# Causal masking of the row-maximum pass in the softmax attention phase, moved from the Tensor engine to the Vector engine

A Trainium2 kernel in raw Bass, reviewed for correctness before it was run.

## The reference

~~~python
import numpy as np
import jax
import jax.numpy as jnp
def _softmax(x, axis=-1):
    return jax.nn.softmax(x, axis=axis)
def _gelu(x):
    return jax.nn.gelu(x, approximate=True)
def _silu(x):
    return jax.nn.silu(x)
def _sigmoid(x):
    return jax.nn.sigmoid(x)
def _layernorm(x, axis=-1, eps=1e-05):
    m = jnp.mean(x, axis=axis, keepdims=True)
    v = jnp.var(x, axis=axis, keepdims=True)
    return (x - m) / jnp.sqrt(v + eps)
def _scatter_add(tgt, idx, src, axis=0):
    return tgt.at[idx].add(src)
def _segment_sum(src, seg, n):
    return jax.ops.segment_sum(src, seg, n)
kernel_name = 'mk_decoder_postln_d1_seqx_r4_4b5d56'
def setup_inputs(seed: int=0):
    np.random.seed(seed)
    _w = jnp.asarray
    def _rec_inputs():
        import jax
        import jax.numpy as jnp
        _rk = jax.random.key(seed)
        x = 7.22e-05 + 1 * jax.random.normal(jax.random.fold_in(_rk, 1), (4, 1024, 256), jnp.float32)
        _lenS = 1024 - jax.random.randint(jax.random.fold_in(_rk, 7), (4,), 0, max(1, 1024 // 4) + 1, jnp.int32)
        _lenS2 = 154 - jax.random.randint(jax.random.fold_in(_rk, 8), (4,), 0, max(1, 154 // 4) + 1, jnp.int32)
        _ctx_1024P = jax.random.normal(jax.random.fold_in(_rk, 11), (4, 16, 256), jnp.float32)
        _ctx_1024c = jax.random.dirichlet(jax.random.fold_in(_rk, 511), 0.3 * jnp.ones((16,), jnp.float32), (4, 154))
        _ctx_1024t = jnp.einsum('bsk,bkd->bsd', _ctx_1024c, _ctx_1024P)
        _ctx_1024t = _ctx_1024t * jax.lax.rsqrt(jnp.mean(jnp.square(_ctx_1024t)) + 1e-12) * 0.953939
        ctx_1024 = 0.000227908 + 0.99994 * (_ctx_1024t + 0.3 * jax.random.normal(jax.random.fold_in(_rk, 611), (4, 154, 256), jnp.float32))
        return (x, ctx_1024)
    x, ctx_1024 = _rec_inputs()
    def _L0_attn_setup():
        import jax, jax.numpy as jnp
        import numpy as np
        import math
        N_HEAD = 16
        EPS = 1e-06
        def _phi(x, omega):
            m = omega.shape[1]
            proj = jnp.einsum('bhtd,dm->bhtm', x, omega)
            norm_sq_half = 0.5 * jnp.sum(x * x, axis=-1, keepdims=True)
            return jnp.exp(proj - norm_sq_half) / math.sqrt(m)
        key = jax.random.key(seed)
        ks = jax.random.split(key, 4)
        B, T, C = (2, 256, 256)
        d_h, m = (C // N_HEAD, 128)
        x = jax.random.normal(ks[0], (B, T, C), dtype=jnp.float32)
        W_attn = jax.random.normal(ks[1], (C, 3 * C), dtype=jnp.float32) * (1.0 / math.sqrt(C))
        b_attn = jnp.zeros((3 * C,), dtype=jnp.float32)
        W_proj = jax.random.normal(ks[2], (C, C), dtype=jnp.float32) * (1.0 / math.sqrt(C))
        b_proj = jnp.zeros((C,), dtype=jnp.float32)
        omega = jax.random.normal(ks[3], (d_h, m), dtype=jnp.float32)
        return {'x': x, 'W_attn': W_attn, 'b_attn': b_attn, 'W_proj': W_proj, 'b_proj': b_proj, 'omega': omega}
    _L0_attn_all = _L0_attn_setup()
    _L0_attn_in = {k: v for k, v in _L0_attn_all.items() if k in ('W_attn', 'b_attn', 'W_proj', 'b_proj', 'omega')}
    del _L0_attn_all
    def _L0_xattn_setup():
        import jax, jax.numpy as jnp
        import numpy as np
        EMBED_DIM = 256
        N_HEAD = 16
        HEAD_DIM = EMBED_DIM // N_HEAD
        key = jax.random.key(seed)
        k1, k2, k3, k4, k5, k6 = jax.random.split(key, 6)
        B, T, MEM = (4, 512, 64)
        x = jax.random.normal(k1, (B, T, EMBED_DIM), dtype=jnp.float32)
        ext_mem = jax.random.normal(k2, (B, MEM, EMBED_DIM), dtype=jnp.float32)
        W_attn = jax.random.normal(k3, (EMBED_DIM, 3 * EMBED_DIM), dtype=jnp.float32) / np.sqrt(EMBED_DIM)
        b_attn = jax.random.normal(k4, (3 * EMBED_DIM,), dtype=jnp.float32) * 0.02
        W_proj = jax.random.normal(k5, (EMBED_DIM, EMBED_DIM), dtype=jnp.float32) / np.sqrt(EMBED_DIM)
        b_proj = jax.random.normal(k6, (EMBED_DIM,), dtype=jnp.float32) * 0.02
        return {'x': x, 'ext_mem': ext_mem, 'W_attn': W_attn, 'b_attn': b_attn, 'W_proj': W_proj, 'b_proj': b_proj}
    _L0_xattn_all = _L0_xattn_setup()
    _L0_xattn_in = {k: v for k, v in _L0_xattn_all.items() if k in ('W_attn', 'b_attn', 'W_proj', 'b_proj')}
    del _L0_xattn_all
    def _L0_ffn_setup():
        import jax, jax.numpy as jnp
        import numpy as np
        B, S, H = (1, 512, 256)
        E, K = (16, 4)
        G, TG = (4, 2)
        I_MOE = 128
        N_SH = 2
        SCALE = 2.5
        def _mlp(x, gw, uw, dw):
            return jax.nn.silu(x @ gw.T) * (x @ uw.T) @ dw.T
        def _route(x2d, router_weight, e_bias):
            T = x2d.shape[0]
            scores = jax.nn.sigmoid(x2d @ router_weight.T)
            sc = scores + e_bias[None, :]
            group_scores = jnp.sum(jax.lax.top_k(sc.reshape(T, G, E // G), 2)[0], axis=-1)
            _, gidx = jax.lax.top_k(group_scores, TG)
            gmask = jnp.zeros((T, G), sc.dtype).at[jnp.arange(T)[:, None], gidx].set(1.0)
            smask = jnp.repeat(gmask, E // G, axis=1)
            masked = jnp.where(smask > 0, sc, 0.0)
            _, tidx = jax.lax.top_k(masked, K)
            tw = jnp.take_along_axis(scores, tidx, axis=1)
            tw = tw / (jnp.sum(tw, axis=-1, keepdims=True) + 1e-20)
            tw = tw * SCALE
            return (tidx, tw)
        def _moe_forward(hidden_states, router_weight, e_bias, gate_w, up_w, down_w, sh_gate_w, sh_up_w, sh_down_w):
            orig_shape = hidden_states.shape
            x = hidden_states.reshape(-1, H)
            T = x.shape[0]
            tidx, tw = _route(x, router_weight, e_bias)
            g = jnp.einsum('th,eih->tei', x, gate_w)
            u = jnp.einsum('th,eih->tei', x, up_w)
            h = jax.nn.silu(g) * u
            yo = jnp.einsum('tei,ehi->teh', h, down_w)
            combine = jnp.zeros((T, E), tw.dtype).at[jnp.arange(T)[:, None], tidx].add(tw)
            routed = jnp.einsum('te,teh->th', combine, yo)
            shared = _mlp(hidden_states.reshape(-1, H), sh_gate_w, sh_up_w, sh_down_w)
            return (routed + shared).reshape(orig_shape)
        key = jax.random.key(seed)
        ks = jax.random.split(key, 9)
        s = 0.02
        return {'hidden_states': jax.random.normal(ks[0], (B, S, H), jnp.float32), 'router_weight': jax.random.normal(ks[1], (E, H), jnp.float32) * s, 'e_bias': jnp.zeros((E,), jnp.float32), 'gate_w': jax.random.normal(ks[2], (E, I_MOE, H), jnp.float32) * s, 'up_w': jax.random.normal(ks[3], (E, I_MOE, H), jnp.float32) * s, 'down_w': jax.random.normal(ks[4], (E, H, I_MOE), jnp.float32) * s, 'sh_gate_w': jax.random.normal(ks[5], (N_SH * I_MOE, H), jnp.float32) * s, 'sh_up_w': jax.random.normal(ks[6], (N_SH * I_MOE, H), jnp.float32) * s, 'sh_down_w': jax.random.normal(ks[7], (H, N_SH * I_MOE), jnp.float32) * s}
    _L0_ffn_all = _L0_ffn_setup()
    _L0_ffn_in = {k: v for k, v in _L0_ffn_all.items() if k in ('router_weight', 'e_bias', 'gate_w', 'up_w', 'down_w', 'sh_gate_w', 'sh_up_w', 'sh_down_w')}
    del _L0_ffn_all
    return {'x': x, 'ctx_1024': ctx_1024, 'L0_attn_W_attn': _L0_attn_in['W_attn'], 'L0_attn_b_attn': _L0_attn_in['b_attn'], 'L0_attn_W_proj': _L0_attn_in['W_proj'], 'L0_attn_b_proj': _L0_attn_in['b_proj'], 'L0_attn_omega': _L0_attn_in['omega'], 'L0_xattn_W_attn': _L0_xattn_in['W_attn'], 'L0_xattn_b_attn': _L0_xattn_in['b_attn'], 'L0_xattn_W_proj': _L0_xattn_in['W_proj'], 'L0_xattn_b_proj': _L0_xattn_in['b_proj'], 'L0_ffn_router_weight': _L0_ffn_in['router_weight'], 'L0_ffn_e_bias': _L0_ffn_in['e_bias'], 'L0_ffn_gate_w': _L0_ffn_in['gate_w'], 'L0_ffn_up_w': _L0_ffn_in['up_w'], 'L0_ffn_down_w': _L0_ffn_in['down_w'], 'L0_ffn_sh_gate_w': _L0_ffn_in['sh_gate_w'], 'L0_ffn_sh_up_w': _L0_ffn_in['sh_up_w'], 'L0_ffn_sh_down_w': _L0_ffn_in['sh_down_w']}
def reference(x, ctx_1024, L0_attn_W_attn, L0_attn_b_attn, L0_attn_W_proj, L0_attn_b_proj, L0_attn_omega, L0_xattn_W_attn, L0_xattn_b_attn, L0_xattn_W_proj, L0_xattn_b_proj, L0_ffn_router_weight, L0_ffn_e_bias, L0_ffn_gate_w, L0_ffn_up_w, L0_ffn_down_w, L0_ffn_sh_gate_w, L0_ffn_sh_up_w, L0_ffn_sh_down_w):
    import jax
    import jax.numpy as jnp
    def _L0_attn_ref(x, W_attn, b_attn, W_proj, b_proj, omega):
        import jax, jax.numpy as jnp
        import numpy as np
        import math
        N_HEAD = 16
        EPS = 1e-06
        def _phi(x, omega):
            m = omega.shape[1]
            proj = jnp.einsum('bhtd,dm->bhtm', x, omega)
            norm_sq_half = 0.5 * jnp.sum(x * x, axis=-1, keepdims=True)
            return jnp.exp(proj - norm_sq_half) / math.sqrt(m)
        B, T, C = x.shape
        nh = N_HEAD
        d_h = C // nh
        qkv = x @ W_attn + b_attn
        q, k, v = jnp.split(qkv, 3, axis=-1)
        q = q.reshape(B, T, nh, d_h).transpose(0, 2, 1, 3)
        k = k.reshape(B, T, nh, d_h).transpose(0, 2, 1, 3)
        v = v.reshape(B, T, nh, d_h).transpose(0, 2, 1, 3)
        scale = 1.0 / math.sqrt(d_h)
        q = q * scale
        k = k * scale
        phi_q = _phi(q, omega)
        phi_k = _phi(k, omega)
        kv = phi_k[..., :, None] * v[..., None, :]
        S = jnp.cumsum(kv, axis=2)
        Z = jnp.cumsum(phi_k, axis=2)
        num = jnp.einsum('bhtm,bhtmd->bhtd', phi_q, S)
        den = jnp.einsum('bhtm,bhtm->bht', phi_q, Z)[..., None] + EPS
        y = num / den
        y = y.transpose(0, 2, 1, 3).reshape(B, T, C)
        return y @ W_proj + b_proj
    def _L0_xattn_ref(x, ext_mem, W_attn, b_attn, W_proj, b_proj):
        import jax, jax.numpy as jnp
        import numpy as np
        EMBED_DIM = 256
        N_HEAD = 16
        HEAD_DIM = EMBED_DIM // N_HEAD
        B, T, C = x.shape
        qkv = x @ W_attn + b_attn
        q, k, v = jnp.split(qkv, 3, axis=2)
        to_heads = lambda t: t.reshape(B, -1, N_HEAD, HEAD_DIM).transpose(0, 2, 1, 3)
        q, k, v = (to_heads(q), to_heads(k), to_heads(v))
        mem_k = to_heads(ext_mem)
        k = jnp.concatenate([mem_k, k], axis=2)
        v = jnp.concatenate([mem_k, v], axis=2)
        mem_len = k.shape[2] - T
        att = jnp.einsum('bhtd,bhsd->bhts', q, k) * (1.0 / np.sqrt(HEAD_DIM))
        causal = jnp.tril(jnp.ones((T, T), dtype=bool))
        full_mask = jnp.concatenate([jnp.ones((T, mem_len), dtype=bool), causal], axis=1)
        att = jnp.where(full_mask[None, None], att, -jnp.inf)
        att = jax.nn.softmax(att, axis=-1)
        y = jnp.einsum('bhts,bhsd->bhtd', att, v)
        y = y.transpose(0, 2, 1, 3).reshape(B, T, C)
        return y @ W_proj + b_proj
    def _L0_ffn_ref(hidden_states, router_weight, e_bias, gate_w, up_w, down_w, sh_gate_w, sh_up_w, sh_down_w):
        import jax, jax.numpy as jnp
        import numpy as np
        B, S, H = (1, 512, 256)
        E, K = (16, 4)
        G, TG = (4, 2)
        I_MOE = 128
        N_SH = 2
        SCALE = 2.5
        def _mlp(x, gw, uw, dw):
            return jax.nn.silu(x @ gw.T) * (x @ uw.T) @ dw.T
        def _route(x2d, router_weight, e_bias):
            T = x2d.shape[0]
            scores = jax.nn.sigmoid(x2d @ router_weight.T)
            sc = scores + e_bias[None, :]
            group_scores = jnp.sum(jax.lax.top_k(sc.reshape(T, G, E // G), 2)[0], axis=-1)
            _, gidx = jax.lax.top_k(group_scores, TG)
            gmask = jnp.zeros((T, G), sc.dtype).at[jnp.arange(T)[:, None], gidx].set(1.0)
            smask = jnp.repeat(gmask, E // G, axis=1)
            masked = jnp.where(smask > 0, sc, 0.0)
            _, tidx = jax.lax.top_k(masked, K)
            tw = jnp.take_along_axis(scores, tidx, axis=1)
            tw = tw / (jnp.sum(tw, axis=-1, keepdims=True) + 1e-20)
            tw = tw * SCALE
            return (tidx, tw)
        def _moe_forward(hidden_states, router_weight, e_bias, gate_w, up_w, down_w, sh_gate_w, sh_up_w, sh_down_w):
            orig_shape = hidden_states.shape
            x = hidden_states.reshape(-1, H)
            T = x.shape[0]
            tidx, tw = _route(x, router_weight, e_bias)
            g = jnp.einsum('th,eih->tei', x, gate_w)
            u = jnp.einsum('th,eih->tei', x, up_w)
            h = jax.nn.silu(g) * u
            yo = jnp.einsum('tei,ehi->teh', h, down_w)
            combine = jnp.zeros((T, E), tw.dtype).at[jnp.arange(T)[:, None], tidx].add(tw)
            routed = jnp.einsum('te,teh->th', combine, yo)
            shared = _mlp(hidden_states.reshape(-1, H), sh_gate_w, sh_up_w, sh_down_w)
            return (routed + shared).reshape(orig_shape)
        return _moe_forward(hidden_states, router_weight, e_bias, gate_w, up_w, down_w, sh_gate_w, sh_up_w, sh_down_w)
    x = _layernorm(x + _L0_attn_ref(x, L0_attn_W_attn, L0_attn_b_attn, L0_attn_W_proj, L0_attn_b_proj, L0_attn_omega), axis=-1)
    x = _layernorm(x + _L0_xattn_ref(x, ctx_1024, L0_xattn_W_attn, L0_xattn_b_attn, L0_xattn_W_proj, L0_xattn_b_proj), axis=-1)
    x = _layernorm(x + _L0_ffn_ref(x, L0_ffn_router_weight, L0_ffn_e_bias, L0_ffn_gate_w, L0_ffn_up_w, L0_ffn_down_w, L0_ffn_sh_gate_w, L0_ffn_sh_up_w, L0_ffn_sh_down_w), axis=-1)
    return x
_drawn_inputs = setup_inputs
def setup_inputs(seed=0):
    import zlib
    import numpy as np
    out = dict(_drawn_inputs(seed))
    spreads = {'L0_attn_b_attn': (0.0, 0.1), 'L0_attn_b_proj': (0.0, 0.1), 'L0_ffn_e_bias': (0.0, 0.489)}
    factors = {'L0_attn_omega': 2.992,
     'L0_xattn_b_attn': 3.822,
     'L0_xattn_b_proj': 2.794,
     'L0_ffn_router_weight': 8.0,
     'L0_ffn_gate_w': 3.823,
     'L0_ffn_up_w': 3.754,
     'L0_ffn_down_w': 3.775,
     'L0_ffn_sh_gate_w': 3.394,
     'L0_ffn_sh_up_w': 3.361,
     'L0_ffn_sh_down_w': 3.374}
    for name, (base, spread) in spreads.items():
        noise = np.random.default_rng([zlib.crc32(name.encode()), seed]).standard_normal(out[name].shape)
        drawn = base * np.exp(spread * noise) if base else spread * noise
        out[name] = jnp.asarray(drawn.astype(out[name].dtype))
    for name, factor in factors.items():
        out[name] = (out[name] * factor).astype(out[name].dtype)
    return out
~~~

## The kernel before

This version passed the check below.

Parts that the change does not touch are left out, as marked.

~~~python
from contextlib import ExitStack
import concourse.bass as bass
from concourse import mybir
F32 = mybir.dt.float32
BF16 = mybir.dt.bfloat16
F32R = mybir.dt.float32r
ALU = mybir.AluOpType
ACT = mybir.ActivationFunctionType
AX = mybir.AxisListType
B, T, C = 4, 1024, 256
HEADS, HD = 16, 16
FEAT = 128
MEM = 154
EXPERTS, SHARED, INNER = 16, 2, 128
ALL_EXPERTS = EXPERTS + SHARED
TOPK, GROUPS, TOP_GROUPS, ROUTE_SCALE = 4, 4, 2, 2.5
LN_EPS = 1e-5
DEN_EPS = 1e-6
P = 128
TILE = 512
HALVES = T // TILE
CT = C // P
TB = TILE // P
QUADS = HEADS // 4
NQ = B * QUADS
BLOCKS = T // P
V1 = HD + 1
VW = 4 * V1
PARTS = 3
LEFT = ((0, 3, 0, 1), (3, 2, 1, 1), (5, 1, 2, 1))
RIGHT = ((0, 3, 0, 3), (3, 2, 0, 2), (5, 1, 0, 1))
SIX = 6
STACK = SIX * HD
STACK1 = STACK + PARTS
START = 1
BIG = 3.0e38
MEMR = MEM - P
MEMW = P + 32
class Phase:
# ... lines 40 to 49 left out
    def sb(self, name, shape, dt=F32):
        return self.ctx.enter_context(self.nc.sbuf_tensor(f"{self.name}_{name}", shape, dt))
    def ps(self, name, shape, dt=F32):
        return self.ctx.enter_context(self.nc.psum_tensor(f"{self.name}_{name}", shape, dt))
    def sem(self, name):
        self.held.append(self.nc.alloc_semaphore(f"{self.name}_{name}"))
        return self.held[-1]
    def chain_sem(self):
        self.held.append(self.nc.alloc_semaphore(f"{self.name}_chain"))
# ... lines 59 to 78 left out
QUAD_ROWS = 4 * HD
def load_stack(eng, dst, parts, quad, order, sem):
    for first, count, part, n in order:
        src = parts[part:part + n, bass.ds(quad * QUAD_ROWS, QUAD_ROWS)].rearrange("r (d h) t -> r d (h t)", d=HD)
        if n < count:
            src = src.broadcast_to([count, *src.shape[1:]])
        eng.dma_start(dst[first * HD:(first + count) * HD].rearrange("p h t -> p (h t)"), src).then_inc(sem, 16)
def three_passes(nc, out, left, right, start, stop):
    nc.tensor.matmul(out, left[0], right[1], start=start, stop=False)
    nc.tensor.matmul(out, left[1], right[0], start=False, stop=False)
    return nc.tensor.matmul(out, left[0], right[0], start=False, stop=stop)
def project(nc, io):
    xT, w_d, bT_d, bv_d, v_out = io["xT1"], io["w1"], io["bT1"], io["bv1"], io["v"]
    out = (io["q_parts"], io["k_parts"])
    NS = 2 * CT
# ... lines 94 to 292 left out
def linear_attention(nc, io):
    SLOTS = QUADS
    ROUNDS = NQ // SLOTS
    with Phase(nc, "la") as ph:
# ... lines 297 to 321 left out
        LOADS = 9
        N_CONST = 5
# ... lines 324 to 329 left out
        def _(sp):
            ph.start(sp)
            for first, count, part, n in RIGHT:
                src = io["omega_parts"][part:part + n]
                sp.dma_start(omega[first * HD:(first + count) * HD, :], src).then_inc(consts_in, 16)
            sp.dma_start(cap[:, :, :], io["cap"]).then_inc(consts_in, 16)
            sp.dma_start(ident[:, :], io["ident"]).then_inc(consts_in, 16)
            def load(kk, pr):
                heads = bass.ds(kk * HEADS + pr * 4, 4)
                for side, (dst, stored_parts) in enumerate(((q[pr], io["q_parts"]), (k[pr], io["k_parts"]))):
                    load_stack(sp, dst, stored_parts, kk * SLOTS + pr, LEFT, landed[pr])
                    sp.dma_start(dst[STACK:STACK1], io["norms"].rearrange("n (h s) t -> n h s t", s=2)[:, heads, side]).then_inc(landed[pr], 16)
                sp.dma_start(v[pr][:, :, :], io["v"][bass.ds(kk * (SLOTS * T) + pr * T, T)]
                             .rearrange("(n p) w -> p n w", p=P)).then_inc(landed[pr], 16)
# ... lines 344 to 357 left out
        def _(pe):
            pe.wait_ge(consts_in, 16 * N_CONST + START)
            pe.wait_ge(cleared, 3 + START)
            def features(kk, pr, c):
                if c == 0:
# ... lines 363 to 365 left out
                nc.tensor.matmul(ps_kT[:, :, :], omega[:, :], k[pr][:, :, cols],
                                 start=True, stop=True).then_inc(kT_ps, 1)
                pe.wait_ge(qT_done, step(kk, pr, c) + START)
                nc.tensor.matmul(ps_qT[:, :, :], omega[:, :], q[pr][:, :, cols],
                                 start=True, stop=True).then_inc(qT_ps, 1)
                if c < BLOCKS - 1:
                    pe.wait_ge(k_done, state_step(kk, pr, c) + START)
# ... lines 373 to 375 left out
            def quad(kk, pr, following):
                for c in range(BLOCKS):
# ... lines 378 to 408 left out
                    if c < BLOCKS - 1:
                        pe.wait_ge(stateT_done, state_step(kk, pr, c) + 1 + START)
                        pe.wait_ge(state_done, state_step(kk, pr, c) + START)
                        nc.tensor.transpose(ps_state[:, 0:P], stateT[:, :], ident[:, :]).then_inc(state_ps, 1)
            features(0, 0, 0)
            with pe.Fori(0, ROUNDS - 1) as kk:
# ... lines 415 to 445 left out
        def _(dve):
            nc.vector.memset(omega[STACK:STACK1, :], 1.0).then_inc(cleared, 1)
            nc.vector.memset(ps_y[:, :], 0.0).then_inc(cleared, 1)
            nc.vector.memset(ps_stateT[:, :], 0.0).then_inc(cleared, 1)
            dve.wait_ge(consts_in, 16 * N_CONST + START)
            with dve.Fori(0, ROUNDS) as kk:
# ... lines 452 to 472 left out
def close_attention(nc, io, stage, weights=None):
# ... lines 474 to 476 left out
    AHEAD = 1 if on else 2
    out = (io["q_parts"], io["k_parts"])
    NS = 2 * CT
    with Phase(nc, f"cl{stage}") as ph:
# ... lines 481 to 528 left out
        N_CONST = 6 if on else 4
        LOADS = 5
# ... lines 531 to 556 left out
        def _(sp):
# ... lines 558 to 566 left out
            sp.dma_start(bias[:, :, :], io[f"bo{stage}"]).then_inc(consts_in, 16)
            sp.dma_start(ident[:, :], io["ident"]).then_inc(consts_in, 16)
            if on:
                sp.dma_start(w_qkv[:, :, :], io["w2"].rearrange("(a p) n -> p a n", p=P)).then_inc(consts_in, 16)
# ... lines 571 to 602 left out
            with sp.Fori(0, B - 1) as b:
                batch_row(b, True)
            batch_row(B - 1, False)
            for half in range(HALVES):
                sp.wait_ge(stored[half], 16 * B + START)
# ... lines 608 to 616 left out
        def _(pool):
# ... lines 618 to 623 left out
            def inputs(b, half):
# ... lines 625 to 630 left out
                nc.gpsimd.tensor_tensor(yn[:, half], y[:, half], inv[:, half], ALU.mult).then_inc(scaled, 1)
                nc.gpsimd.tensor_tensor(xb[:, half], x[:, half], bias[:, :, :], ALU.add).then_inc(biased, 1)
            def root(b, half):
                pool.wait_ge(var_ready, tile(b, half) + 1 + START)
                pool.sem_inc(turn, 1)
                nc.gpsimd.tensor_tensor(rstd[:, :], var[:, :], power[:, :], ALU.pow).then_inc(rooted, 1)
            inputs(0, 0)
# ... lines 638 to 648 left out
        def _(pe):
# ... lines 650 to 680 left out
            def turn_scores(b, half):
# ... lines 682 to 684 left out
                for t in range(TB):
                    last = nc.tensor.transpose(ps_s[:, t], scoreT[:, t * P:(t + 1) * P], ident[:, :])
                last.then_inc(s_ps, 1)
            def row(b, first, more):
                for half in range(HALVES):
                    pe.wait_ge(normed[half], b + 1 + START)
                    pe.wait_ge(t_done, tile(b, half) + START)
                    for a in range(CT):
                        for t in range(TB):
                            last = nc.tensor.transpose(ps_t[:, a, t * P:(t + 1) * P], xn[:, half, t, a * P:(a + 1) * P], ident[:, :])
                    last.then_inc(t_ps, 1)
                    if not on and not (first and half == 0):
                        turn_scores(*((b, 0) if half else (b - 1, 1)))
                    row_ahead, half_ahead = (half + AHEAD) // HALVES, (half + AHEAD) % HALVES
# ... lines 699 to 704 left out
            for half in range(AHEAD):
                out_project(0, half)
            row(0, True, True)
            with pe.Fori(1, B - 1) as b:
                row(b, False, True)
            row(B - 1, False, False)
            if not on:
                turn_scores(B - 1, 1)
        @blk.scalar
        def _(act):
# ... lines 715 to 719 left out
            if not on:
                act.wait_ge(cleared, 1 + START)
            def store_scores(b, half):
                n = tile(b, half)
# ... lines 724 to 727 left out
                act.dma_start(io["score"][bass.ds(b * T + half * TILE, TILE)].rearrange("(n p) e -> p n e", p=P),
                              score[:, half]).then_inc(scores_out[half], 16)
            def row(b, first, more):
                for half in range(HALVES):
                    n = tile(b, half)
# ... lines 733 to 738 left out
                    if not on:
                        if not (first and half == 0):
                            store_scores(*((b, 0) if half else (b - 1, 1)))
                        act.wait_ge(r_ps, n + 1 + START)
                        nc.scalar.activation(scoreT[0:32, :], ps_r[:, :], ACT.Sigmoid).then_inc(r_done, 1)
                    if on:
                        for s in range(NS):
# ... lines 746 to 750 left out
                            nc.scalar.activation(full[:, s], ps_qk[:, s % 2], ACT.Identity,
                                                 bias=bias_qk[:, s:s + 1]).then_inc(qk_full[s % 2], 1)
            row(0, True, True)
            with act.Fori(1, B - 1) as b:
                row(b, False, True)
            row(B - 1, False, False)
            if not on:
                store_scores(B - 1, 1)
        @blk.vector
        def _(dve):
# ... lines 761 to 763 left out
            else:
                nc.vector.memset(scoreT[:, :], 0.0).then_inc(cleared, 1)
            dve.wait_ge(first_in, 16 * CT + START)
            if eps:
                chain.link(nc.vector.tensor_scalar(inv[:, 0], inv[:, 0], eps, None, ALU.add))
            nc.vector.reciprocal(inv[:, 0], inv[:, 0]).then_inc(first_inv, 1)
            dve.wait_ge(den_in, 16 + START)
            if eps:
                chain.link(nc.vector.tensor_scalar(den[:, :], den[:, :], eps, None, ALU.add))
            nc.vector.reciprocal(den[:, :], den[:, :]).then_inc(den_inv, 1)
            dve.wait_ge(consts_in, 16 * N_CONST + START)
            def sum_up(b, half):
# ... lines 776 to 779 left out
                for t in range(0, TB, 2):
                    ins = nc.vector.tensor_tensor(z[:, t:t + 2], ps_o[:, half % AHEAD, t:t + 2], xb[:, half, t:t + 2], ALU.add)
                ins.then_inc(summed, 1)
                dve.wait_ge(summed, n + 1 + START)
# ... lines 784 to 803 left out
            def copy_v(b, half):
                dve.wait_ge(v_ps, tile(b, half) + 1 + START)
                dve.wait_ge(v_out[half], b * (16 * TB) + START)
                for t in range(TB):
                    last = nc.vector.tensor_tensor(v[:, half, t, :, 0:HD],
                                                   ps_v[:, t].rearrange("p (h d) -> p h d", d=HD),
                                                   bias_v[:, :].rearrange("p (h d) -> p h d", d=HD), ALU.add)
                last.then_inc(v_full, 1)
            def row(b, more):
# ... lines 813 to 826 left out
            with dve.Fori(0, B - 1) as b:
                row(b, True)
            row(B - 1, False)
KEY_BLOCKS = TILE // P
def score_groups():
    groups, unit = [], 0
    for half in range(HALVES):
# ... lines 834 to 837 left out
        for blk in range((half + 1) * KEY_BLOCKS):
            groups.append((half, "causal", blk, max(0, blk - half * KEY_BLOCKS) * P, [unit, unit + 1]))
            unit += 2
    return groups, unit
GROUPS_OF_QUAD, UNITS = score_groups()
DIAGONALS = 2 * BLOCKS
BANK = 512
MAX_PIECES = [(j, t, n, n * BANK, min(MEM + (t + 1) * P, (n + 1) * BANK))
              for t in range(BLOCKS) for j in range(4) for n in range(-(-(MEM + (t + 1) * P) // BANK))]
PIECES = len(MAX_PIECES)
PIECE_SLOTS = 3
MAX_BANKS = 3
START_PIECES = 4
TURN_BANK = START_PIECES % MAX_BANKS
def piece_banks():
    places, used = [], [0] * MAX_BANKS
    for m in range(PIECES):
        bank = (m + (m >= START_PIECES)) % MAX_BANKS
        places.append((bank, used[bank]))
        used[bank] += 1
    return places, used
PIECE_BANK, BANK_USES = piece_banks()
AFTER_TURN = [m for m in range(START_PIECES, PIECES) if PIECE_BANK[m][0] == TURN_BANK][0]
def pieces_between(lead):
    steps = []
    for half, kind, kb, first, units in GROUPS_OF_QUAD:
        steps += [2 * (TILE - first)] * len(units) + [4 * (TILE - first) if kind != "rest" else 2 * TILE]
    reduction = [64 + hi - lo for _, _, _, lo, hi in MAX_PIECES]
    order = [reduction[(lead + i) % PIECES] for i in range(PIECES)]
    through, at, done, total = [], 0, 0, sum(order)
    for n, cost in enumerate(steps):
        at += cost
        while done < PIECES and sum(order[:done + 1]) <= total * at / sum(steps):
            done += 1
        through.append(done)
    through[-1] = PIECES
    return through
LAG = 2
PROB_SLOTS = 2 * (LAG + 1)
def prob_slot(g, u):
    return (g * UNITS + u) % PROB_SLOTS
def softmax_attention(nc, io, weights):
    SLOTS = QUADS
    with Phase(nc, "sa") as ph:
        ident = ph.sb("ident", [P, P])
        eye = ph.sb("eye", [P, P], BF16)
        later_f = ph.sb("later_f", [P, P])
        later = ph.sb("later", [P, P], BF16)
        q = [ph.sb(f"q{i}", [STACK1, 4, T], BF16) for i in range(SLOTS)]
        k = [ph.sb(f"k{i}", [STACK1, 4, T], BF16) for i in range(SLOTS)]
        km = [ph.sb(f"km{i}", [STACK1, 4, MEMW], BF16) for i in range(SLOTS)]
        v = [ph.sb(f"v{i}", [P, BLOCKS, VW]) for i in range(SLOTS)]
        vm = [ph.sb(f"vm{i}", [P, VW + P]) for i in range(SLOTS)]
        prob = ph.sb("prob", [P, PROB_SLOTS, 2, TILE])
        y = ph.sb("y", [P, 2, T])
        piece_max = ph.sb("piece_max", [P, 4, BLOCKS, PIECE_SLOTS])
        neg_max = ph.sb("neg_max", [P, 4 * BLOCKS])
        max_rest = ph.sb("max_rest", [4 * BLOCKS, P])
        max_parts = ph.sb("max_parts", [4 * BLOCKS, 2, PARTS, P], BF16)
        ps_s = ph.ps("ps_s", [P, 2, 2, TILE])
        ps_m = ph.ps("ps_m", [P, MAX_BANKS, BANK])
        ps_y = ph.ps("ps_y", [P, TILE])
        turned = ps_m[0:4 * BLOCKS, TURN_BANK, 0:P]
        consts_in, cleared, chain_sem = ph.sem("consts_in"), ph.sem("cleared"), ph.chain_sem()
        landed, max_in, stored = ph.sems("landed", SLOTS), ph.sems("max_in", SLOTS), ph.sems("stored", 2)
        scored = ph.sem("scored")
        expd = ph.sems("expd", 2)
        masked, summed = ph.sem("masked"), ph.sem("summed")
        turn = ph.sem("turn")
        y_done = ph.sem("y_done")
        piece_ps, piece_done = ph.sem("piece_ps"), ph.sems("piece_done", MAX_BANKS)
        max_done, max_ps, max_split = ph.sem("max_done"), ph.sem("max_ps"), ph.sem("max_split")
        LOADS = 11
        LEAD = 14
        def quad_before(b, g):
            return b * QUADS + g
        def after(b, g, n=1):
            nb, ng = b + (g + n) // QUADS, (g + n) % QUADS
            return None if isinstance(nb, int) and nb >= B else (nb, ng)
        blk = ph.block()
        @blk.sync
        def _(sp):
            ph.start(sp)
            for dst, name in ((ident, "ident"), (later_f, "later")):
                sp.dma_start(dst[:, :], io[name]).then_inc(consts_in, 16)
            def load(b, g):
                load_stack(sp, q[g], io["q_parts"], quad_before(b, g), LEFT, landed[g])
                load_stack(sp, k[g], io["k_parts"], quad_before(b, g), RIGHT, landed[g])
                load_stack(sp, km[g], io["mem_parts"], quad_before(b, g), RIGHT, landed[g])
                sp.dma_start(v[g][:, :, :], io["v"][bass.ds(b * (QUADS * T) + g * T, T)]
                             .rearrange("(n p) w -> p n w", p=P)).then_inc(landed[g], 16)
                sp.dma_start(vm[g][:, :], io["mem"][bass.ds(b * (QUADS * P) + g * P, P)]).then_inc(landed[g], 16)
            def maxima(b, g):
                sp.wait_ge(max_split, quad_before(b, g) + 1 + START)
                for part in range(PARTS):
                    sp.dma_start(q[g][STACK + part:STACK + part + 1].rearrange("a h t -> a (h t)"),
                                 max_parts[:, g % 2, part]).then_inc(max_in[g], 16)
            def batch_row(b, last):
                for g in range(QUADS):
                    if not (last and g == QUADS - 1):
                        maxima(*after(b, g))
                    if last:
                        for e in range(g * W_SLOTS // QUADS, (g + 1) * W_SLOTS // QUADS):
                            weights.load(sp, io, e)
                    sp.wait_ge(y_done, (quad_before(b, g) + 1) * HALVES + START)
                    sp.dma_start(io["y"][bass.ds(b * (QUADS * P) + g * P, P)], y[:, g % 2]).then_inc(stored[g % 2], 16)
                    if not last:
                        load(b + 1, g)
            for g in range(QUADS):
                sp.wait_ge(cleared, g + 1 + (g > 0) + START)
                load(0, g)
            maxima(0, 0)
            with sp.Fori(0, B - 1) as b:
                batch_row(b, False)
            batch_row(B - 1, True)
            for pr in range(2):
                sp.wait_ge(stored[pr], NQ // 2 * 16 + START)
        @blk.tensor
        def _(pe):
            pe.wait_ge(consts_in, 32 + START)
            pe.wait_ge(cleared, 2 + START)
            def piece(b, g, m):
                j, t, _, lo, hi = MAX_PIECES[m]
                s, before = PIECE_BANK[m]
                if m == 0:
                    pe.wait_ge(landed[g], b * (16 * LOADS) + 16 * LOADS + START)
                qs = q[g][0:STACK, j, t * P:(t + 1) * P]
                pe.wait_ge(piece_done[s], quad_before(b, g) * BANK_USES[s] + before + START)
                if m == AFTER_TURN:
                    pe.wait_ge(max_split, quad_before(b, g) + START)
                if lo == 0:
                    nc.tensor.matmul(ps_m[:, s, 0:MEM], qs, km[g][0:STACK, j, 0:MEM], start=True, stop=True, skip_group_check=True)
                a = max(lo, MEM)
                last = nc.tensor.matmul(ps_m[:, s, a - lo:hi - lo], qs, k[g][0:STACK, j, a - MEM:hi - MEM],
                                        start=lo > 0, stop=True, skip_group_check=True)
                a, e = max(lo, MEM + t * P), hi
                if a < e:
                    first = MEM + t * P
                    last = nc.tensor.matmul(ps_m[:, s, a - lo:e - lo], eye[:, :], later[:, a - first:e - first],
                                            start=False, stop=True, skip_group_check=True)
                last.then_inc(piece_ps, 1)
            def turn_maxima(b, g):
                pe.wait_ge(max_done, quad_before(b, g) + 1 + START)
                if after(b, g) is not None:
                    pe.wait_ge(piece_done[TURN_BANK], (quad_before(b, g) + 1) * BANK_USES[TURN_BANK]
                               + PIECE_BANK[AFTER_TURN][1] + START)
                nc.tensor.transpose(turned, neg_max[:, :], ident[:, :]).then_inc(max_ps, 1)
            def scores(b, g, group, u):
                half, kind, kb, first, units = group
                s = u % 2
                pe.wait_ge(expd[s], quad_before(b, g) * (UNITS // 2) + u // 2 + START)
                queries = slice(half * TILE + first, (half + 1) * TILE)
                if kind == "rest":
                    for j in range(4):
                        last = nc.tensor.matmul(ps_s[32 * j:32 * j + 32, s, 0], km[g][:, j, P:MEMW], q[g][:, j, queries],
                                                start=True, stop=True)
                else:
                    for jj in range(2):
                        j = 2 * (u - units[0]) + jj
                        keys = km[g][:, j, 0:P] if kind == "memory" else k[g][:, j, kb * P:(kb + 1) * P]
                        last = nc.tensor.matmul(ps_s[:, s, jj, 0:TILE - first], keys, q[g][:, j, queries], start=True, stop=True)
                last.then_inc(scored, 1)
            def sums(b, g, group, n_masked, finish):
                half, kind, kb, first, units = group
                for u in units:
                    pe.wait_ge(expd[u % 2], quad_before(b, g) * (UNITS // 2) + u // 2 + 1 + START)
                if n_masked:
                    pe.wait_ge(masked, quad_before(b, g) * DIAGONALS + n_masked + START)
                if kind == "rest":
                    pe.wait_ge(y_done, quad_before(b, g) * HALVES + half + START)
                    last = nc.tensor.matmul(ps_y[:, :], vm[g][:, VW:VW + P], prob[:, prob_slot(g, units[0]), 0],
                                            start=True, stop=True, skip_group_check=True)
                else:
                    for j in range(4):
                        values = vm[g][:, j * V1:(j + 1) * V1] if kind == "memory" else v[g][:, kb, j * V1:(j + 1) * V1]
                        last = nc.tensor.matmul(ps_y[32 * j:32 * j + V1, first:TILE], values,
                                                prob[:, prob_slot(g, units[j // 2]), j % 2, 0:TILE - first],
                                                start=False, stop=True, skip_group_check=True)
                if finish:
                    last.then_inc(summed, 1)
# ... lines 1018 to 1057 left out
        def _(act):
# ... lines 1059 to 1062 left out
            with act.Fori(0, B) as b:
                for g in range(QUADS):
                    for half, kind, kb, first, units in GROUPS_OF_QUAD:
                        for u in units:
                            s, slot = u % 2, prob_slot(g, u)
                            act.wait_ge(scored, quad_before(b, g) * UNITS + u + 1 + START)
                            if kind == "rest":
                                src, dst = ps_s[:, s, 0], prob[:, slot, 0]
                            else:
                                src, dst = ps_s[:, s, :, 0:TILE - first], prob[:, slot, :, 0:TILE - first]
                            nc.scalar.activation(dst, src, ACT.Exp, scale=HD ** -0.5).then_inc(expd[s], 1)
                        if kind == "memory" and half == 1:
                            copy_half(b, g, 0)
                        if kind == "memory" and half == 0 and g > 0:
                            copy_half(b, g - 1, 1)
                copy_half(b, QUADS - 1, 1)
        @blk.gpsimd
        def _(pool):
            with pool.Fori(0, B) as b:
                for g in range(QUADS):
                    for half, kind, kb, first, units in GROUPS_OF_QUAD:
                        if kind == "causal" and kb >= half * KEY_BLOCKS:
                            for u in units:
                                pool.wait_ge(expd[u % 2], quad_before(b, g) * (UNITS // 2) + u // 2 + 1 + START)
                                pool.sem_inc(turn, 1)
                                square = prob[:, prob_slot(g, u), :, 0:P]
                                nc.gpsimd.affine_select(out=square, in_=square, compare_op=ALU.is_ge, fill=0.0, base=0,
                                                        pattern=[[0, 2], [1, P]], channel_multiplier=-1).then_inc(masked, 1)
        @blk.vector
        def _(dve):
            chain = Chain(dve, chain_sem)
            chain.link(nc.vector.memset(piece_max[:, :, :, :], -BIG))
            nc.vector.memset(ps_y[:, :], 0.0)
            for i in range(SLOTS):
                chain.link(nc.vector.memset(km[i][STACK:STACK1, :, :], 0.0))
                nc.vector.memset(km[i][STACK:STACK1, :, 0:MEM], 1.0)
                nc.vector.memset(k[i][STACK:STACK1, :, :], 1.0).then_inc(cleared, 1)
                if i == 0:
                    dve.wait_ge(consts_in, 32 + START)
                    nc.vector.tensor_copy(eye[:, :], ident[:, :])
                    nc.vector.tensor_copy(later[:, :], later_f[:, :]).then_inc(cleared, 1)
            FIRST_PIECES = START_PIECES + 1
            def reduce_pieces(b, g, first, end):
                for m in range(first, end):
                    j, t, n, lo, hi = MAX_PIECES[m]
                    dve.wait_ge(piece_ps, quad_before(b, g) * PIECES + m + 1 + START)
                    s = PIECE_BANK[m][0]
                    nc.vector.tensor_reduce(piece_max[:, j, t, n:n + 1], ps_m[:, s, 0:hi - lo], AX.X, ALU.max).then_inc(piece_done[s], 1)
            def quad(b, g):
                reduce_pieces(b, g, FIRST_PIECES, PIECES)
                for s in range(MAX_BANKS):
                    dve.wait_ge(piece_done[s], (quad_before(b, g) + 1) * BANK_USES[s] + START)
                nc.vector.tensor_reduce(neg_max[:, :], piece_max[:, :, :, :].rearrange("p h t n -> p (h t) n"),
                                        AX.X, ALU.max, negate=True).then_inc(max_done, 1)
                if after(b, g) is not None:
                    dve.wait_ge(max_done, quad_before(b, g) + 1 + START)
                    reduce_pieces(*after(b, g), 0, FIRST_PIECES)
                dve.wait_ge(max_ps, quad_before(b, g) + 1 + START)
                if g < 2:
                    dve.wait_ge(max_in[g + 2], b * (16 * PARTS) + START)
                else:
                    dve.wait_ge(max_in[g - 2], b * (16 * PARTS) + 16 * PARTS + START)
                to = max_parts[:, g % 2]
                chain.link(nc.vector.tensor_copy(to[:, 0], turned))
                chain.link(nc.vector.tensor_tensor(max_rest[:, :], turned, to[:, 0], ALU.subtract))
                chain.link(nc.vector.tensor_copy(to[:, 1], max_rest[:, :]))
                nc.vector.tensor_tensor(to[:, 2], max_rest[:, :], to[:, 1], ALU.subtract).then_inc(max_split, 1)
            reduce_pieces(0, 0, 0, FIRST_PIECES)
            with dve.Fori(0, B - 1) as b:
                chain.restart()
                for g in range(QUADS):
                    quad(b, g)
            chain.restart()
            for g in range(QUADS):
                quad(B - 1, g)
EXPERT_W = 2 * C + C
UP, DOWN = C, 2 * C
NT = B * HALVES
ALLB = NT * TB
STEPS = NT * ALL_EXPERTS
SUMS = EXPERTS + 1
FIRST_BLOCKS = TB
W_SLOTS = 6
class Weights:
    def __init__(self, nc, ph):
        self.nc = nc
        self.raw = ph.sb("raw", [P, W_SLOTS, EXPERT_W])
        self.w_in = ph.sems("w_in", ALL_EXPERTS)
        self.hi_done, self.split = ph.sem("hi_done"), ph.sem("split")
    def add_parts(self, ph):
        self.hi, self.lo = ph.sb("hi", [P, ALL_EXPERTS, EXPERT_W], F32R), ph.sb("lo", [P, ALL_EXPERTS, EXPERT_W], F32R)
    def load(self, eng, io, e):
        if e >= 2 * W_SLOTS:
            eng.wait_ge(self.split, e - W_SLOTS + 1)
        eng.dma_start(self.raw[:, e % W_SLOTS], io["experts"][:, e]).then_inc(self.w_in[e], 16)
    def round_up(self, act, e):
        act.wait_ge(self.w_in[e], 16)
        self.nc.scalar.activation(self.hi[:, e], self.raw[:, e % W_SLOTS], ACT.Copy).then_inc(self.hi_done, 1)
    def remainder(self, pool, e):
        pool.wait_ge(self.hi_done, e + 1)
        self.nc.gpsimd.tensor_tensor(self.lo[:, e], self.raw[:, e % W_SLOTS], self.hi[:, e].bitcast(F32), ALU.subtract).then_inc(self.split, 1)
def experts(nc, io, weights):
    w_hi, w_lo = weights.hi, weights.lo
    H_SLOTS = 3
    ROUTE_FIRST_OPS, ROUTE_OPS = 4, 2
    with Phase(nc, "mo") as ph:
# ... lines 1169 to 1195 left out
        def down_of(k):
            n, e = divmod(k, ALL_EXPERTS)
            return n * SUMS + max(0, e - 1) + 1
        @blk.sync
        def _(sp):
# ... lines 1201 to 1228 left out
        def _(pe):
            def gate_up(k):
# ... lines 1231 to 1236 left out
                if k >= 2:
                    pe.wait_ge(multiplied, k - 1)
                for first, ps, ready in ((0, ps_g, g_ps), (UP, ps_u, u_ps)):
                    for a in range(CT):
                        cols = slice(first + a * INNER, first + (a + 1) * INNER)
                        last = three_passes(nc, ps[:, s], (w_hi[:, e, cols], w_lo[:, e, cols]), (x_hi[:, n % 2, a], x_lo[:, n % 2, a]),
                                            start=a == 0, stop=a == CT - 1)
# ... lines 1244 to 1308 left out
        def _(dve):
            chain = Chain(dve, chain_sem)
            tt, ts = nc.vector.tensor_tensor, nc.vector.tensor_scalar
            link = chain.link
            def route(lo, hi):
                n = hi - lo
                at = slice(lo, hi)
                link(tt(biased[:, at], score[:, at], e_bias[:, at], ALU.add))
                yield
                four = biased[:, at].rearrange("p n (g a b) -> p n g a b", g=GROUPS, a=2)
                tt(pair_hi[:, at], four[:, :, :, :, 0], four[:, :, :, :, 1], ALU.max)
                yield
                link(tt(pair_lo[:, at], four[:, :, :, :, 0], four[:, :, :, :, 1], ALU.min))
                yield
                tt(g1[:, at], pair_hi[:, at, :, 0], pair_hi[:, at, :, 1], ALU.max)
                yield
                tt(g2[:, at], pair_hi[:, at, :, 0], pair_hi[:, at, :, 1], ALU.min)
                yield
                link(tt(g3[:, at], pair_lo[:, at, :, 0], pair_lo[:, at, :, 1], ALU.max))
                yield
                link(tt(g2[:, at], g2[:, at], g3[:, at], ALU.max))
                yield
                link(tt(gsum[:, at], g1[:, at], g2[:, at], ALU.add))
                yield
                for d in range(1, GROUPS):
                    m = GROUPS - d
                    link(tt(gge[:, at, 0:m], gsum[:, at, 0:m], gsum[:, at, d:GROUPS], ALU.is_ge))
                    yield
                    link(tt(grank[:, at, d:GROUPS], grank[:, at, d:GROUPS], gge[:, at, 0:m], ALU.add))
                    yield
                    link(tt(grank[:, at, 0:m], grank[:, at, 0:m], gge[:, at, 0:m], ALU.subtract))
# ... lines 1340 to 1348 left out
                yield
                for i in range(lo, hi):
                    last = nc.vector.max(largest[:, i], biased[:, i])
                    if i + 1 < hi:
                        yield
                link(last)
# ... lines 1355 to 1359 left out
                yield
                link(nc.vector.tensor_reduce(wsum[:, at], keep[:, at], AX.X, ALU.add))
                yield
                link(ts(wsum[:, at], wsum[:, at], -1.0, float(TOPK), ALU.mult, ALU.add))
                yield
                counts = (equal, up_to[0], up_to[1], up_to[0], up_to[1])
                for i, (source, target) in enumerate(zip(counts, counts[1:])):
                    d = 2 ** i
                    nc.vector.tensor_copy(target[:, at, 0:d], source[:, at, 0:d])
                    yield
                    link(tt(target[:, at, d:], source[:, at, d:], source[:, at, 0:EXPERTS - d], ALU.add))
                    yield
                link(tt(equal_kept[:, at], target[:, at], wsum[:, at].unsqueeze(2).broadcast_to([P, n, EXPERTS]), ALU.is_le))
                yield
                link(tt(equal[:, at], equal[:, at], equal_kept[:, at], ALU.mult))
                yield
                link(tt(keep[:, at], keep[:, at], equal[:, at], ALU.add))
                yield
                link(tt(keep[:, at], keep[:, at], score[:, at], ALU.mult))
                yield
                link(nc.vector.tensor_reduce(wsum[:, at], keep[:, at], AX.X, ALU.add))
                yield
                link(ts(wsum[:, at], wsum[:, at], 1e-20, None, ALU.add))
                yield
                link(nc.vector.reciprocal(wsum[:, at], wsum[:, at]))
# ... lines 1385 to 1395 left out
            def add_up(n, i):
                s = (n * SUMS + i) % 2
                dve.wait_ge(o_ps, n * SUMS + i + 1)
                if i == 0:
# ... lines 1400 to 1402 left out
                    for t in range(0, TB, 2):
                        last = tt(acc[:, t:t + 2], ps_o[:, s, t:t + 2], x[:, n % 2, t:t + 2], ALU.add)
                else:
                    dve.wait_ge(added, n * SUMS + i)
                    for t in range(TB):
                        last = nc.vector.scalar_tensor_tensor(acc[:, t], ps_o[:, s, t], keep[:, n * TB + t, i - 1:i],
                                                              acc[:, t], ALU.mult, ALU.add)
                last.then_inc(added, 1)
            def close(n, following):
# ... lines 1412 to 1456 left out
SCRATCH = {
# ... lines 1458 to 1462 left out
def decoder_layer(nc, io):
    for name, (shape, dt) in SCRATCH.items():
        if name not in io:
            io[name] = nc.dram_tensor(f"s_{name}", shape, dt).ap()
# ... lines 1467 to 1531 left out
def kernel(**inputs):
# ... lines 1533 to 1537 left out
    io = {n: nc.dram_tensor(n, a.shape, mybir.dt.from_np(a.dtype), kind="ExternalInput").ap() for n, a in arrays.items()}
    io["out"] = nc.dram_tensor("out", (B * T, C), F32, kind="ExternalOutput").ap()
# ... lines 1540 to 1543 left out
~~~

## The change

The row maxima of the causal scores are found piece by piece in three PSUM banks. The change drops the extra identity matmul that added the causal mask in PSUM. The Vector engine instead adds a shifted window of `later` (512 zero columns followed by the 128-column diagonal mask) and takes the maximum in one `tensor_tensor_reduce`. This takes work off the Tensor engine, and pieces that hold no diagonal columns keep the plain `tensor_reduce`.

~~~diff
--- before.py
+++ after.py
@@ -879,11 +879,10 @@
 def softmax_attention(nc, io, weights):
     SLOTS = QUADS
     with Phase(nc, "sa") as ph:
         ident = ph.sb("ident", [P, P])
-        eye = ph.sb("eye", [P, P], BF16)
-        later_f = ph.sb("later_f", [P, P])
-        later = ph.sb("later", [P, P], BF16)
+        later = ph.sb("later", [P, BANK + P])
+        shifted = ph.sb("shifted", [P, 2, BANK])
         q = [ph.sb(f"q{i}", [STACK1, 4, T], BF16) for i in range(SLOTS)]
         k = [ph.sb(f"k{i}", [STACK1, 4, T], BF16) for i in range(SLOTS)]
         km = [ph.sb(f"km{i}", [STACK1, 4, MEMW], BF16) for i in range(SLOTS)]
         v = [ph.sb(f"v{i}", [P, BLOCKS, VW]) for i in range(SLOTS)]
@@ -917,10 +916,10 @@
         blk = ph.block()
         @blk.sync
         def _(sp):
             ph.start(sp)
-            for dst, name in ((ident, "ident"), (later_f, "later")):
-                sp.dma_start(dst[:, :], io[name]).then_inc(consts_in, 16)
+            sp.dma_start(ident[:, :], io["ident"]).then_inc(consts_in, 16)
+            sp.dma_start(later[:, BANK:BANK + P], io["later"]).then_inc(consts_in, 16)
             def load(b, g):
                 load_stack(sp, q[g], io["q_parts"], quad_before(b, g), LEFT, landed[g])
                 load_stack(sp, k[g], io["k_parts"], quad_before(b, g), RIGHT, landed[g])
                 load_stack(sp, km[g], io["mem_parts"], quad_before(b, g), RIGHT, landed[g])
@@ -969,13 +968,8 @@
                     nc.tensor.matmul(ps_m[:, s, 0:MEM], qs, km[g][0:STACK, j, 0:MEM], start=True, stop=True, skip_group_check=True)
                 a = max(lo, MEM)
                 last = nc.tensor.matmul(ps_m[:, s, a - lo:hi - lo], qs, k[g][0:STACK, j, a - MEM:hi - MEM],
                                         start=lo > 0, stop=True, skip_group_check=True)
-                a, e = max(lo, MEM + t * P), hi
-                if a < e:
-                    first = MEM + t * P
-                    last = nc.tensor.matmul(ps_m[:, s, a - lo:e - lo], eye[:, :], later[:, a - first:e - first],
-                                            start=False, stop=True, skip_group_check=True)
                 last.then_inc(piece_ps, 1)
             def turn_maxima(b, g):
                 pe.wait_ge(max_done, quad_before(b, g) + 1 + START)
                 if after(b, g) is not None:
@@ -1098,16 +1092,21 @@
                 nc.vector.memset(km[i][STACK:STACK1, :, 0:MEM], 1.0)
                 nc.vector.memset(k[i][STACK:STACK1, :, :], 1.0).then_inc(cleared, 1)
                 if i == 0:
                     dve.wait_ge(consts_in, 32 + START)
-                    nc.vector.tensor_copy(eye[:, :], ident[:, :])
-                    nc.vector.tensor_copy(later[:, :], later_f[:, :]).then_inc(cleared, 1)
+                    chain.link(nc.vector.memset(later[:, 0:BANK], 0.0))
+                    dve.sem_inc(cleared, 1)
             FIRST_PIECES = START_PIECES + 1
             def reduce_pieces(b, g, first, end):
                 for m in range(first, end):
                     j, t, n, lo, hi = MAX_PIECES[m]
                     dve.wait_ge(piece_ps, quad_before(b, g) * PIECES + m + 1 + START)
                     s = PIECE_BANK[m][0]
+                    first = MEM + t * P
+                    if first < hi:
+                        nc.vector.tensor_tensor_reduce(shifted[:, m % 2, 0:hi - lo], ps_m[:, s, 0:hi - lo], later[:, BANK + lo - first:BANK + hi - first],
+                                                       1.0, -BIG, ALU.add, ALU.max, piece_max[:, j, t, n:n + 1]).then_inc(piece_done[s], 1)
+                        continue
                     nc.vector.tensor_reduce(piece_max[:, j, t, n:n + 1], ps_m[:, s, 0:hi - lo], AX.X, ALU.max).then_inc(piece_done[s], 1)
             def quad(b, g):
                 reduce_pieces(b, g, FIRST_PIECES, PIECES)
                 for s in range(MAX_BANKS):
~~~

## The check

The check is the build for the chip, then a run in the instruction-level simulator with its race detector on. The run must end, and the outputs must be finite and agree with the reference within bounds. The ways it can end:

A. it passes
B. a data race: two accesses to the same memory (SBUF, PSUM or DRAM) that nothing orders, a PSUM bank conflict among them
C. a semaphore race: a wait that different increments can meet, or an increment or clear that is not ordered with a wait and can change what the wait sees
D. deadlock or hang: instructions wait on each other for ever, whether the build finds the cycle, the simulator stops, or the run times out
E. NaN or inf turns up in an output or on the way
F. wrong values: finite, but they differ from the reference by more than the check allows
G. a read of memory that was never written or still holds another tile's data, or an access out of bounds
H. the build refuses the kernel: no space, an operand or instruction that the hardware rules do not allow, or a check of the builder such as low-precision accumulation
I. the chip stops the program with an error

## The review, before the run

**Mask window.** The slice is `later[:, BANK + lo - first:BANK + hi - first]` with `first = MEM + t * P`.
- t=0: lo=0, hi=282, first=154 gives columns 358:640.
- t=2, n=0: 0..512, first=410 gives 102:614. For n=1, 512..538 gives 614:640.
- The branch needs `first < hi` and hi is at most lo+512, so the start is never negative. hi never exceeds first+128, so the end never exceeds 640.
- Partition is the query row in both versions, because identity times `later` was `later`. Safe.

**Rebinding `first`.** `range(first, end)` is evaluated before the loop body rebinds the name. Safe.

**Initialisation of `later`.** The memset covers 0:512 and is linked. The DMA covers 512:640, and the Vector engine waits for `consts_in, 32 + START` before any piece. The two ranges are disjoint. Safe.

**`cleared`.** The k[0] memset gives 1, `dve.sem_inc(cleared, 1)` gives 2 after the link has waited, and k[1] gives 3. The thresholds on SP and PE keep their meaning. Safe.

**Semaphore counts.** Each of the 64 pieces per quad still gives one `piece_ps` and one `piece_done[s]`, since `continue` skips the second reduce. Safe.

**PSUM.** With lo=0 the memory matmul starts the bank, and the key matmul writes the remaining columns with their bits clear. Every column in 0:hi-lo is written. The new instruction has one PSUM input and one SBUF input, within the limit on the Trainium skill page "PSUM — Partial Sum Buffer". Safe.

**Space.** The three old constants took 1 KiB per partition. `later` and `shifted` take 2560 + 4096 bytes. The phase with the raw weights comes to about 143 KB per partition. Safe.

**Numerics.** Masked entries stay finite and lose the maximum; the initial value is -BIG and the scale 1.0. Safe if the positional arguments mean scale, initial value, op0, op1 and accumulator, as they appear to.

**`shifted`, the least trusted place.** No instruction reads it, but every masked piece writes `shifted[:, m % 2, 0:hi - lo]`. Pieces m and m+2 share a slot.
- The only wait before the second write is `dve.wait_ge(piece_ps, ...)` for piece m+2.
- PE issues that piece after waiting for the previous user of its own bank. There are three banks, so in the steady rotation that user is piece m-1. Nothing there shows that the Vector instruction for piece m has finished.
- At the start: pieces 0 to 3 use banks 0, 1, 2, 0 and all are masked. Piece 2 needs `piece_done[2] >= START`, which holds before any reduction. Instructions 0 and 2 both write slot 0, columns 0:282, with no semaphore between them.
- Later, piece 7 uses bank 2, last used by piece 4, so nothing orders it after piece 5. Both are masked and share slot 1.
- Three slots, or indexing by bank `s`, would tie reuse to the `piece_done` chain.

Whether this fails depends on whether the detector accepts queue order for two writes by one engine. The code around it does not rely on that. The 0.0 memset of `km` is linked before the overlapping 1.0 memset, which is a pure write after write. `quad` also waits for `max_done` before `piece_max` is written again, a same-engine hazard with a read first.

The Trainium skill page "VectorE: DVE Perf Modes" says that the drain between Vector instructions is not a data-visibility fence. Its measurements are of read after write, so they do not settle this case. The two slots separate neighbouring instructions only.

**Other doubts.** `tensor_tensor_reduce` appears nowhere else in the code shown, so its acceptance by the build is unproven.

A 28%, B 54%, C 3%, D 2%, E 1%, F 3%, G 1%, H 7%, I 1%.

Forecast: B

## The result

The version failed with a data race.

~~~text
RaceCondition: Single-core race (core 0)
WRITE(sa_shifted) without proper synchronization with prior op WRITE(sa_shifted) which is DVE instruction #923, but this WRITE is only synchronized with DVE instructions through #920.
Prior Instruction I-10264 : DVE TENSOR_TENSOR_REDUCE_ADD_MAX wait:S[sa_piece_ps]>=2 out=[dt.float32@sa_shifted_set:[[1024, 128], [1, 282]], dt.float32@sa_piece_max_set:[[96, 128], [1, 1]]] in=[dt.float32@sa_ps_m_set:[[1536, 128], [1, 282]], dt.float32@sa_later_set+358:[[640, 128], [1, 282]], -300000000000000000000000000000000000000, 1] isa_opcode=174 verify=True op_name=TENSOR_TENSOR_REDUCE_ADD_MAX rd1_en=True subdim=0 shape=CustomDveShape.TTSS imm2=0.0 row=1 perf_max=0 stateful=False 
Current Instruction I-10268 : DVE TENSOR_TENSOR_REDUCE_ADD_MAX wait:S[sa_piece_ps]>=4 out=[dt.float32@sa_shifted_set:[[1024, 128], [1, 282]], dt.float32@sa_piece_max_set+48:[[96, 128], [1, 1]]] in=[dt.float32@sa_ps_m_set+1024:[[1536, 128], [1, 282]], dt.float32@sa_later_set+358:[[640, 128], [1, 282]], -300000000000000000000000000000000000000, 1] isa_opcode=174 verify=True op_name=TENSOR_TENSOR_REDUCE_ADD_MAX rd1_en=True subdim=0 shape=CustomDveShape.TTSS imm2=0.0 row=1 perf_max=0 stateful=False 
~~~

## The repair

A later version passed the same check. Against the failing version:

~~~diff
--- before.py
+++ after.py
@@ -875,19 +875,18 @@
 LAG = 2
 PROB_SLOTS = 2 * (LAG + 1)
 def prob_slot(g, u):
     return (g * UNITS + u) % PROB_SLOTS
 def softmax_attention(nc, io, weights):
     SLOTS = QUADS
     with Phase(nc, "sa") as ph:
         ident = ph.sb("ident", [P, P])
         later = ph.sb("later", [P, BANK + P])
-        shifted = ph.sb("shifted", [P, 2, BANK])
         q = [ph.sb(f"q{i}", [STACK1, 4, T], BF16) for i in range(SLOTS)]
         k = [ph.sb(f"k{i}", [STACK1, 4, T], BF16) for i in range(SLOTS)]
         km = [ph.sb(f"km{i}", [STACK1, 4, MEMW], BF16) for i in range(SLOTS)]
         v = [ph.sb(f"v{i}", [P, BLOCKS, VW]) for i in range(SLOTS)]
         vm = [ph.sb(f"vm{i}", [P, VW + P]) for i in range(SLOTS)]
         prob = ph.sb("prob", [P, PROB_SLOTS, 2, TILE])
         y = ph.sb("y", [P, 2, T])
         piece_max = ph.sb("piece_max", [P, 4, BLOCKS, PIECE_SLOTS])
         neg_max = ph.sb("neg_max", [P, 4 * BLOCKS])
@@ -1097,19 +1096,19 @@
                     dve.sem_inc(cleared, 1)
             FIRST_PIECES = START_PIECES + 1
             def reduce_pieces(b, g, first, end):
                 for m in range(first, end):
                     j, t, n, lo, hi = MAX_PIECES[m]
                     dve.wait_ge(piece_ps, quad_before(b, g) * PIECES + m + 1 + START)
                     s = PIECE_BANK[m][0]
                     first = MEM + t * P
                     if first < hi:
-                        nc.vector.tensor_tensor_reduce(shifted[:, m % 2, 0:hi - lo], ps_m[:, s, 0:hi - lo], later[:, BANK + lo - first:BANK + hi - first],
+                        nc.vector.tensor_tensor_reduce(ps_m[:, s, 0:hi - lo], ps_m[:, s, 0:hi - lo], later[:, BANK + lo - first:BANK + hi - first],
                                                        1.0, -BIG, ALU.add, ALU.max, piece_max[:, j, t, n:n + 1]).then_inc(piece_done[s], 1)
                         continue
                     nc.vector.tensor_reduce(piece_max[:, j, t, n:n + 1], ps_m[:, s, 0:hi - lo], AX.X, ALU.max).then_inc(piece_done[s], 1)
             def quad(b, g):
                 reduce_pieces(b, g, FIRST_PIECES, PIECES)
                 for s in range(MAX_BANKS):
                     dve.wait_ge(piece_done[s], (quad_before(b, g) + 1) * BANK_USES[s] + START)
                 nc.vector.tensor_reduce(neg_max[:, :], piece_max[:, :, :, :].rearrange("p h t n -> p (h t) n"),
                                         AX.X, ALU.max, negate=True).then_inc(max_done, 1)
@@ -1121,25 +1120,22 @@
                     dve.wait_ge(max_in[g + 2], b * (16 * PARTS) + START)
                 else:
                     dve.wait_ge(max_in[g - 2], b * (16 * PARTS) + 16 * PARTS + START)
                 to = max_parts[:, g % 2]
                 chain.link(nc.vector.tensor_copy(to[:, 0], turned))
                 chain.link(nc.vector.tensor_tensor(max_rest[:, :], turned, to[:, 0], ALU.subtract))
                 chain.link(nc.vector.tensor_copy(to[:, 1], max_rest[:, :]))
                 nc.vector.tensor_tensor(to[:, 2], max_rest[:, :], to[:, 1], ALU.subtract).then_inc(max_split, 1)
             reduce_pieces(0, 0, 0, FIRST_PIECES)
-            with dve.Fori(0, B - 1) as b:
+            for b in range(B):
                 chain.restart()
                 for g in range(QUADS):
                     quad(b, g)
-            chain.restart()
-            for g in range(QUADS):
-                quad(B - 1, g)
 EXPERT_W = 2 * C + C
 UP, DOWN = C, 2 * C
 NT = B * HALVES
 ALLB = NT * TB
 STEPS = NT * ALL_EXPERTS
 SUMS = EXPERTS + 1
 FIRST_BLOCKS = TB
 W_SLOTS = 6
 class Weights:
~~~

## Which parts matter

Each of these was run through the same check:

- only the part of the repair at lines 1106 to 1106 (from `nc.vector.tensor_tensor_reduce(shifted[:, m % 2, 0:hi - lo], ps_m[:, s`) of the failing version: passed the check
- only the part of the repair at lines 1130 to 1130 (from `with dve.Fori(0, B - 1) as b:`) of the failing version: failed with a data race, as before
- only the part of the repair at lines 1134 to 1136 (from `chain.restart()`) of the failing version: failed with a data race, as before

## Why

**The fault.** The new instruction must store its elementwise result somewhere, and the change gives it a scratch tile with two slots, `shifted = ph.sb("shifted", [P, 2, BANK])`, written as `shifted[:, m % 2, 0:hi - lo]`. Pieces m and m+2 share a slot. No semaphore is tied to the slots. The only wait ahead of each write is `dve.wait_ge(piece_ps, quad_before(b, g) * PIECES + m + 1 + START)`. It proves that PE filled piece m, and through PE's own waits only what PE had waited for.

PE's wait per piece is on the previous user of its bank: `pe.wait_ge(piece_done[s], ...)`. There are three banks and two scratch slots, so in the steady rotation this proves piece m-3 finished, not piece m-2.

**The reported pair.** For b=0, g=0 and START=1, piece 0 waits for `piece_ps` >= 2 and piece 2 for >= 4. These are the two waits in the message. The second instruction's outputs and input agree: `sa_piece_max_set+48` is j=2, t=0 (24 elements per head), and `sa_ps_m_set+1024` is bank 2.

- Pieces 0 to 3 use banks 0, 1, 2, 0.
- Piece 2 is the first user of bank 2, so PE asks only for `piece_done[2]` >= 1, which START already gives.
- `piece_ps` reaching 4 therefore says nothing about the Vector instruction for piece 0.
- Both write slot 0, columns 0:282. The message says the second is "only synchronized with DVE instructions through #920", while the first is #923.

The detector does not accept queue order on the Vector engine as ordering two writes.

Not every pair is exposed. Piece 4 reuses bank 2 after piece 2, and piece 5 reuses bank 0 after piece 3, so those pairs are ordered by chance. Piece 7 uses bank 2 after piece 4 and has nothing ordering it after piece 5.

**What removes it.** The run of parts decides. Line 1106 alone, which makes the output `ps_m[:, s, 0:hi - lo]`, passed. The result now goes back into the bank it was read from.

- The next PE write to that bank waits for `piece_done[s]`, which this same instruction increments.
- The next Vector write there waits for `piece_ps` of the piece PE put in after that wait.
- `turned` also lies in a piece bank. Its transpose waits for `max_done`, which follows all pieces of the quad. Where a next quad is possible, it also waits for `piece_done[TURN_BANK]`.

The write takes over an existing real order, so this is a cure and not a way of silencing the check. The overwritten scores are not needed: the same instruction takes the maximum, and the next piece starts the bank afresh. The Trainium skill page "PSUM — Partial Sum Buffer" says Vector writes leave the written-bits alone and that 4-byte writes are allowed.

**What has nothing to do with it.** Deleting the `shifted` declaration only frees space. Replacing `dve.Fori(0, B - 1)` by a Python loop and dropping the tail for the last batch do not touch the race: each of those two parts alone failed as before.

**Not settled.** Why the loop was unrolled is not shown. The two loop parts alone stop at the first race, so those runs say nothing about later behaviour. Indexing `shifted` by bank `s` with three slots should also give the order, but it was not run.

## On a chip

Probably only the checker objects. No instruction reads `shifted`, both writers are on one engine, and the wanted result goes to a different element of `piece_max` for each piece of a quad, so the surviving contents of the slot cannot reach an output. This rests on the code; no chip run is shown.

## The review in hindsight

The review named the fault, the pair and the letter. The deciding step was to work out the wait with numbers instead of trusting the alternating index: "Piece 2 needs `piece_done[2] >= START`, which holds before any reduction." Pieces 0 and 2 on slot 0, columns 0:282, are exactly the pair in the message.

The remaining doubt, whether queue order on one engine counts for two writes, stayed open until the run; the review leaned on how the code itself treats such writes: the 0.0 memset of `km` is linked before the overlapping 1.0 memset. The review rightly added that the skill's measurements concern reads after writes and do not decide this case.

Its proposed remedy of indexing by bank `s` uses the same `piece_done` order that the repair gets by writing in place. Its doubt about the build accepting `tensor_tensor_reduce` fell away, since the message shows the instruction running.

## What to carry to other kernels

When a change adds a scratch output that nobody reads, it still needs an order between its writers, even on one engine, TensorE apart. Compare the number of scratch slots with the depth that the existing semaphores prove: here three banks prove piece m-3 in the steady rotation, while two slots need piece m-2. Work out the first trips separately, because waits met by the starting value prove nothing. Writing over an operand whose reuse is already guarded, when its contents are no longer needed, can take over that guard. Check that the increment the guard waits for covers the write, as it does when the writing instruction itself or a later compute instruction of its engine makes it, that nothing else still reads the operand, and in PSUM that the next matmul there overwrites instead of accumulating.
